# A change to a kernel

A Trainium2 kernel in raw Bass. Each change is traced through the code before it is run; then its result is given, and at the end why.

## The inputs

The reference program's inputs, by name, type and shape:

~~~text
L0_attn_hidden_states: float32 [4, 512, 128]
L0_attn_Wq: float32 [128, 128]
L0_attn_bq: float32 [128]
L0_attn_Wk: float32 [128, 128]
L0_attn_bk: float32 [128]
L0_attn_Wv: float32 [128, 128]
L0_attn_bv: float32 [128]
L0_attn_Wo: float32 [128, 128]
L0_attn_bo: float32 [128]
L0_ffn_Ws1: float32 [128, 512]
L0_ffn_bs1: float32 [512]
L0_ffn_Ws2: float32 [256, 128]
L0_ffn_bs2: float32 [128]
L0_ffn_We1: float32 [12, 128, 768]
L0_ffn_be1: float32 [12, 768]
L0_ffn_We2: float32 [12, 384, 128]
L0_ffn_be2: float32 [12, 128]
L0_ffn_Wr: float32 [128, 12]
L0_ffn_br: float32 [12]
L1_attn_W_in: float32 [128, 684]
L1_attn_W_out: float32 [256, 128]
L1_attn_dt_bias: float32 [4]
L1_attn_D_param: float32 [4]
L1_attn_Bn_g: float32 [64]
L1_attn_Bn_b: float32 [64]
L1_attn_Cn_g: float32 [64]
L1_attn_Cn_b: float32 [64]
L1_ffn_router_w: float32 [128, 8]
L1_ffn_w1: float32 [8, 128, 512]
L1_ffn_b1: float32 [8, 512]
L1_ffn_w2: float32 [8, 512, 128]
L1_ffn_b2: float32 [8, 128]
L1_ffn_gamma: float32 [8, 128]
L1_ffn_beta: float32 [8, 128]
~~~

## The kernel

This version passes the check below. Parts that the changes do not touch are left out, as marked.

~~~python
import concourse.bass as bass
from concourse import mybir
from contextlib import ExitStack
import math
FP32 = mybir.dt.float32
BF16 = mybir.dt.bfloat16
FP16 = mybir.dt.float16
I32 = mybir.dt.int32
ALU = mybir.AluOpType
ACT = mybir.ActivationFunctionType
AX = mybir.AxisListType.X
P = 128
D = 128
BATCH, SEQ = 4, 512
TOK = BATCH * SEQ
TILES = TOK // P
TPB = SEQ // P
HEADS, HD = 16, 8
HALF = 64
# ... lines 20 to 23 left out
QK_ROWS = HD * len(Q_PARTS)
MAX_PARTS = 3
ROUND_MAGIC = 12582912.0
class Semaphores:
    def __init__(self, nc):
        self.nc, self.all = nc, []
    def new(self, name):
        self.all.append(self.nc.alloc_semaphore(name=name))
        return self.all[-1]
# ... lines 33 to 35 left out
class Signal:
    def __init__(self, ctx, nc, name):
        self.sem = ctx.new(name)
# ... lines 39 to 43 left out
class Chain:
    def __init__(self, ctx, nc, eng, name):
        self.eng, self.sem, self.n = eng, ctx.new(name), 0
# ... lines 47 to 50 left out
    def loose(self, ins):
        ins.then_inc(self.sem, 1)
        self.n += 1
# ... lines 54 to 61 left out
def stage_begin(nc, m, ctx, A):
    def sg(name):
        return Signal(ctx, nc, "proj_" + name)
# ... lines 65 to 76 left out
    bank = m["bank"]
# ... lines 78 to 81 left out
    with nc.Block() as block:
        @block.gpsimd
        def _(pool):
            g = nc.gpsimd
            def select(t, pattern, base, mult, fill, op, signal):
                signal(g.affine_select(out=t, in_=t, compare_op=op, fill=fill, base=base, pattern=pattern,
                                       channel_multiplier=mult))
# ... lines 89 to 99 left out
            filled(g.iota(m["iota_e"][:, :, :], pattern=[[0, TILES], [1, 12]], base=0, channel_multiplier=0,
                          allow_small_or_imprecise_dtypes=True))
            filled(g.iota(m["iota_j"][:, :], pattern=[[1, m["iota_j"].shape[1]]], base=0, channel_multiplier=0,
                          allow_small_or_imprecise_dtypes=True))
            pool.wait_ge(filled.sem, filled.n)
            select(m["identb"][:, :], [[-1, P]], 0, 1, 1.0, ALU.not_equal, done)
            edge, twin, _ = band_parts(m)
# ... lines 107 to 120 left out
        def _(pe):
            pe.wait_ge(ident_made.sem, 1)
            pe.wait_ge(w_in, 16 * 6)
            for i in range(4):
                last = nc.tensor.transpose(bank(7)[:, i * D:(i + 1) * D], m["Wraw"][:, i * D:(i + 1) * D], m["ident"][:, :])
            wT_ps(last)
            def x_t(b):
                pe.wait_ge(x_in[b], 16)
                if b >= 2:
                    pe.wait_ge(xT_sb.sem, b - 1)
                for c in range(TPB):
                    last = nc.tensor.transpose(bank(b % 2)[:, c * P:(c + 1) * P], m["X"][:, b * TPB + c, :], m["ident"][:, :])
                xT_ps(last)
            x_t(0)
            for b in range(BATCH):
                if b + 1 < BATCH:
                    x_t(b + 1)
                if b == 0:
                    pe.wait_ge(wT_sb.sem, 1)
                pe.wait_ge(xT_sb.sem, b + 1)
                xT = m["XT"][:, b * SEQ:(b + 1) * SEQ]
                for i in range(2):
                    if b >= 2:
                        pe.wait_ge(rest.sem, qk(b - 2, i))
                    qk_ps(nc.tensor.matmul(bank(QK_BANKS[i][b % 2]), lhsT=m["WT"][:, i * D:(i + 1) * D], rhs=xT, start=True, stop=True))
                if b >= 1:
                    pe.wait_ge(v_sb.sem, 3 * b)
                for w in range(5):
                    lo, hi = max(0, P * w - HALF), min(SEQ, P * w + HALF)
                    out = (bank(4)[0:HALF, 384:512] if w == 0 else bank(5)[0:HALF, 0:P] if w == 4
                           else bank(4)[:, (w - 1) * P:w * P])
                    last = nc.tensor.matmul(out, lhsT=xT[:, lo:hi], rhs=m["WT"][:, 2 * D:3 * D], start=True, stop=True)
                v_ps(last)
        @block.scalar
        def _(act):
            for b in range(BATCH):
                nc.scalar.dma_start(m["X"][:, b * TPB:(b + 1) * TPB, :],
                                    A["L0_attn_hidden_states"][b].rearrange("(c p) d -> p c d", p=P)).then_inc(x_in[b], 16)
                if b == 0:
                    for i, w in ((2, "Wv"), (3, "Wo")):
                        nc.scalar.dma_start(m["Wraw"][:, i * D:(i + 1) * D], A["L0_attn_" + w]).then_inc(w_in, 16)
            act.wait_ge(wT_ps.sem, 1)
            wT_sb(nc.scalar.copy(m["WT"][:, :], bank(7)))
            def x_copy(b):
                act.wait_ge(xT_ps.sem, b + 1)
                xT_sb(nc.scalar.copy(m["XT"][:, b * SEQ:(b + 1) * SEQ], bank(b % 2)))
            def heads(b, i):
                act.wait_ge(qk_ps.sem, qk(b, i))
                head(nc.scalar.activation(PARTS[i][:, b, 0, :], bank(QK_BANKS[i][b % 2]), ACT.Identity, bias=m["bqk"][:, i:i + 1]))
            def middles(b, i):
                act.wait_ge(rest.sem, qk(b, i))
                middle(nc.scalar.copy(PARTS[i][:, b, 1, :], m["rest"][:, i, :]))
            x_copy(0)
            act.wait_ge(b_in, 16 * 4)
            for b in range(BATCH):
                heads(b, 0)
                if b + 1 < BATCH:
                    x_copy(b + 1)
                heads(b, 1)
                middles(b, 0)
                middles(b, 1)
        @block.vector
        def _(dve):
# ... lines 184 to 219 left out
        def _(sp):
            for i, w in enumerate(("Wq", "Wk")):
                for odd in range(2):
                    sp.dma_start(m["Wraw"][HALF * odd:HALF * (odd + 1), i * D:(i + 1) * D],
                                 A["L0_attn_" + w].rearrange("(g o d) n -> o d g n", o=2, d=HD)[odd]).then_inc(w_in, 16)
            sp.dma_start(m["shared_row"][:, :], A["L0_ffn_bs2"].rearrange("(o n) -> o n", o=1).to_broadcast([12, D])).then_inc(bias[0], 16)
            load_biases(sp, m, A["L0_ffn_be1"], A["L0_ffn_be2"], bias[0])
            for i, name in enumerate(("bq", "bk")):
                for odd in range(2):
                    sp.dma_start(m["bqk"][HALF * odd:HALF * (odd + 1), i:i + 1],
                                 A["L0_attn_" + name].rearrange("(g o d x) -> o d g x", o=2, d=HD, x=1)[odd],
                                 allow_slow_non_contiguous=True).then_inc(b_in, 16)
            for name in ("bv", "bo"):
                sp.dma_start(m[name][:, :], A["L0_attn_" + name].rearrange("(o n) -> o n", o=1).to_broadcast([P, D])).then_inc(rows_in, 16)
            place_biases(sp, m, 0, *bias)
            sp.wait_ge(band_made.sem, 2)
            sp.dma_start(m["band"][HALF:P, 0:256], m["band"][0:HALF, 0:256]).then_inc(band_in, 16)
            sp.wait_ge(krep_ones.sem, 1)
            for i in range(2):
                sp.wait_ge(head.sem, qk(0, i))
                replicate(sp, m, 0, m["replicated"][0], i, 0)
            load_shared0(sp, A, m, m["shared0"])
            biases_placed(sp, *bias)
            sp.wait_ge(band_in, 16)
# ... lines 244 to 263 left out
def split_biases(v, dve, m, l, link, loaded, split, moved, zeroed, shared_row=None):
# ... lines 265 to 285 left out
def replicate(sp, m, b, sem, i, part, first=0, end=HEADS):
    dst, which = ((m["qrep"], Q_PARTS), (m["krep"], K_PARTS))[i]
    rows = [r for r in range(len(which)) if which[r] == part]
# ... lines 289 to 299 left out
def stage_attention(nc, m, ctx, A):
    def sg(name):
        return Signal(ctx, nc, "att_" + name)
# ... lines 303 to 308 left out
    bank = m["bank"]
# ... lines 310 to 352 left out
    with nc.Block() as block:
        @block.tensor
        def _(pe):
            def free(unit):
                i = number[unit]
                if i >= 3:
                    kind, b, k = units[i - 3]
# ... lines 360 to 363 left out
            def maxima(b, i):
# ... lines 365 to 370 left out
                for g in range(2):
                    for s in range(2):
# ... lines 373 to 375 left out
                        for o in range(2):
                            rows = slice(HALF * o, HALF * o + QK_ROWS)
# ... lines 378 to 381 left out
                if j in (0, TPB - 1):
                    s, c0 = (0, 0) if j == 0 else (1, P)
                    for o in range(2):
                        rows = slice(HALF * o, HALF * (o + 1))
                        nc.tensor.matmul(out[HALF * s:HALF * (s + 1), o, :, c0:c0 + HALF], lhsT=twin[rows, 0:HALF], rhs=full[rows, :, :],
                                         start=False, stop=False, skip_group_check=True)
                for o in range(2):
                    rows = slice(HALF * o, HALF * (o + 1))
# ... lines 390 to 401 left out
            def scores_t(b, i):
# ... lines 403 to 410 left out
                for g in range(2):
                    for o in range(2):
                        rows = slice(HALF * o, HALF * o + QK_ROWS + MAX_PARTS)
# ... lines 414 to 444 left out
                cT_ps(nc.tensor.transpose(bank(7)[:, 0:P], m["ctx"][:, n % 2, :], m["ident"][:, :]))
# ... lines 446 to 488 left out
        def _(dve):
# ... lines 490 to 513 left out
                ctx_sb(v.tensor_tensor(m["ctx"][:, n % 2, :].rearrange("p (h d) -> p h d", h=HEADS), o[:, :, 0:HD],
                                       bcast_last(m["rden"][:, :], HD), ALU.mult))
# ... lines 516 to 518 left out
                r_sb(v.tensor_tensor(m["R"][:, n, :], bank(7)[:, P:2 * P], m["R"][:, n, :], ALU.add))
# ... lines 520 to 528 left out
                xb_sb(v.tensor_tensor(m["R"][:, tiles, :], m["X"][:, tiles, :], bcast_mid(m["bo"][:, :], TPB), ALU.add))
# ... lines 530 to 561 left out
        def _(act):
# ... lines 563 to 612 left out
        def _(pool):
            def other_part(i, part, first=0, end=HEADS):
                replicate(nc.gpsimd, m, 1, m["replicated_rest"][1], i, part, first, end)
            other_part(0, 1)
            pool.wait_ge(mT_sb.sem, 1)
            place_half(nc.gpsimd, 0, 0, 1, placed_odd[0])
            other_part(1, 1, 0, 1)
            pool.wait_ge(mT_sb.sem, 2)
            place_half(nc.gpsimd, 0, 1, 1, placed_odd[1])
            other_part(1, 1, 1)
            other_part(0, 2)
            other_part(1, 2)
            for b in range(BATCH):
                for w in range(WINDOWS):
                    keys = HALF if w in (0, 4) else P
                    n = b * WINDOWS + w
                    for quad in range(QUADS):
                        pool.wait_ge(exped.sem, n * QUADS + quad + 1)
                        t = m["PT"][0:keys, n % 3, 4 * quad:4 * quad + 4, :]
                        if w >= 1:
                            last = nc.gpsimd.affine_select(out=t[:, :, 0:P], in_=t[:, :, 0:P], compare_op=ALU.is_ge, fill=0.0,
                                                           base=0, pattern=[[0, 4], [1, P]], channel_multiplier=-1)
                        if w <= 3:
                            last = nc.gpsimd.affine_select(out=t[:, :, P:2 * P], in_=t[:, :, P:2 * P], compare_op=ALU.is_ge,
                                                           fill=0.0, base=HALF if w == 0 else 0,
                                                           pattern=[[0, 4], [-1, P]], channel_multiplier=1)
                        masked(last)
        @block.sync
        def _(sp):
            def place(b, j):
                sp.wait_ge(mT_sb.sem, b * TPB + j + 1)
                place_half(sp, b, j, 0, placed[b][j])
                if not by_two(b, j):
                    place_half(sp, b, j, 1, placed[b][j])
# ... lines 647 to 656 left out
            place(0, 0)
            first_parts(1, 1, 0, 1)
            place(0, 1)
            first_parts(1, 1, 1)
            first_parts(2, 0)
            place(0, 2)
            first_parts(2, 1)
            place(0, 3)
            other_parts(2)
            place(1, 0)
            place(1, 1)
            place(1, 2)
# ... lines 669 to 671 left out
            place(1, 3)
            other_parts(3)
            place(2, 0)
            place(2, 1)
            for b in range(1, BATCH):
                replicated(sp, m, b)
            place(2, 2)
            expert_weights(0)
            place(2, 3)
            expert_weights(1)
            for j in range(TPB):
                place(3, j)
# ... lines 684 to 690 left out
def transpose_x(nc, pe, m, x_ps, x_sb, banks):
    for q in range(TILES // 4):
        if q >= 2:
            pe.wait_ge(x_sb.sem, q - 1)
        for c in range(4):
            last = nc.tensor.transpose(m["bank"](banks[q % 2])[:, c * P:(c + 1) * P], m["X"][:, 4 * q + c, :], m["ident"][:, :])
        x_ps(last)
def copy_xt(nc, act, m, x_ps, x_sb, banks):
    for q in range(TILES // 4):
# ... lines 700 to 705 stand in the diff
        return Signal(ctx, nc, f"moe{layer}_" + name)
    glu = shared = layer == 0
    slots_n = SLOTS[layer]
    KN = 2 * TILES
    KC = HID // P
    UPC = 2 * KC if glu else KC
    UP = UPC * P
    WIDE = UP + UPC
    SIDE = 1 if glu else 2
    spread, rooted, inverted, normed, cast = sg("spread"), sg("rooted"), sg("inverted"), sg("normed"), sg("cast")
    xT_ps, xT_sb, l_ps, picked, c_ps = sg("xT_ps"), sg("xT_sb"), sg("l_ps"), sg("picked"), sg("c_ps")
    gap, gexp, hots, i_ps, token, tables = sg("gap"), sg("gexp"), sg("hots"), sg("i_ps"), sg("token"), sg("tables")
    sh_ps, sh_act, prod, base_ps, base_sb = sg("sh_ps"), sg("sh_act"), sg("prod"), sg("base_ps"), sg("base_sb")
    spilled = ctx.new(f"moe{layer}_spilled")
    down_loaded = ctx.new(f"moe{layer}_down_loaded")
    bT_ps, bias_sb, w_sb = sg("bT_ps"), sg("bias_sb"), sg("w_sb")
    x_ps, x_sb, g_ps, h_ps, gelu, act_sb = sg("x_ps"), sg("x_sb"), sg("g_ps"), sg("h_ps"), sg("gelu"), sg("act_sb")
    y_ps, y_sb, res_sb, moments, scatter = sg("y_ps"), sg("y_sb"), sg("res_sb"), sg("moments"), sg("scatter")
    loaded = [ctx.new(f"moe{layer}_loaded{i}") for i in range(slots_n)]
    stored = [ctx.new(f"moe{layer}_stored{i}") for i in range(slots_n)]
    act_done = act_sb if glu else gelu
    y_read = y_sb if glu else res_sb
    x_used = x_ps if glu else res_sb
    per_tile = 1 if glu else KC
    bank = m["bank"]
# ... lines 731 to 749 left out
    with nc.Block() as block:
        @block.tensor
        def _(pe):
# ... lines 753 to 758 left out
            def counts():
                pe.wait_ge(picked.sem, 1)
                if layer == 0:
# ... lines 762 to 768 left out
            def inverse():
                pe.wait_ge(hots.sem, 1)
                for i in range(KN):
                    last = nc.tensor.matmul(bank(3)[:, 0:NT], lhsT=m["lo_hot"][:, :, i], rhs=m["hi_hot"][:, 1, 0:NT, i],
# ... lines 773 to 795 left out
            def x_t(t):
                pe.wait_ge(loaded[t % slots_n], 16 * (t // slots_n + 1))
# ... lines 798 to 837 left out
                    last = nc.tensor.transpose(bank(T_BANKS[q])[:, n % 4 * P:(n % 4 + 1) * P], m["X"][:, n, :], m["ident"][:, :])
# ... lines 839 to 897 left out
        def _(act):
# ... lines 899 to 923 left out
            def activate(t):
                act.wait_ge((g_ps if glu else h_ps).sem, t + 1)
# ... lines 926 to 931 left out
                src, dst, first = (g_bank(t), m["gate"], KC) if glu else (a_bank(t), m["act_sb"], 0)
# ... lines 933 to 936 left out
            def y_copy(t):
                act.wait_ge(y_ps.sem, t + 1)
                if t >= slots_n:
                    act.wait_ge(stored[t % slots_n], 16 * (t // slots_n))
                y_sb(nc.scalar.copy(m["y_sb"][:, t % slots_n, :], y_bank(t)))
# ... lines 942 to 947 left out
            for t in range(2, NT):
                if t + 2 < NT:
                    x_copy(t + 2)
                activate(t)
                if glu:
                    y_copy(t - 2)
            if glu:
                y_copy(NT - 2)
                y_copy(NT - 1)
        @block.vector
        def _(dve):
            v = nc.vector
            link = Chain(ctx, nc, dve, f"moe{layer}_chain")
# ... lines 961 to 963 left out
            link.loose(v.tensor_tensor(less, bcast_mid(m["iota_j"][:, 0:E], E), bcast_last(m["iota_j"][:, 0:E], E), ALU.is_lt))
# ... lines 965 to 967 left out
            for n in range(TILES):
                normed(v.tensor_scalar(m["X"][:, n, :], m["R"][:, n, :], m["mv"][:, n, 0:1], m["rstd"][:, n:n + 1], ALU.subtract, ALU.mult))
# ... lines 970 to 977 left out
            for k in range(2):
                top = m["top"][:, k, :]
                link(v.tensor_reduce(top, L, AX, ALU.max))
                link(v.tensor_tensor(EQ, L, bcast_last(top, E), ALU.is_equal))
                link(v.scalar_tensor_tensor(VAL, EQ, -100.0, iota_e, ALU.mult, ALU.add))
                link(v.tensor_reduce(m["first"][:, :], VAL, AX, ALU.min))
                link(v.tensor_tensor(OH[k], VAL, bcast_last(m["first"][:, :], E), ALU.is_equal))
# ... lines 985 to 1003 left out
            link(v.tensor_scalar(m["base"][:, 0:E], start, float(P), None, ALU.mult))
            link(v.tensor_tensor(OFF, cum, bcast_mid(m["base"][:, 0:E], TILES), ALU.add))
            both, oh = m["both"][:, :, 0:TILES * E], m["oh"][:, :, 0:TILES * E]
            link(v.tensor_tensor(both, oh, bcast_mid(m["rt"][3][:, 0:TILES * E], 2), ALU.mult))
# ... lines 1008 to 1014 stand in the diff
            link.loose(v.tensor_copy(hi16, hi))
            link(v.scalar_tensor_tensor(lo16, hi, -float(P), posf, ALU.mult, ALU.add))
            dve.wait_ge(tables.sem, 2)
            hot = m["hi_hot"][:, :, 0:NT, :]
            link.loose(v.tensor_tensor(m["lo_hot"][:, :, :], m["iota_ji"][:, :, :], bcast_mid(lo16, P), ALU.is_equal))
            link(v.tensor_tensor(hot[:, 0, :, :], m["iota_ji"][:, 0:NT, :], bcast_mid(hi16, NT), ALU.is_equal))
            hots(v.tensor_tensor(hot[:, 1, :, :], hot[:, 0, :, :], bcast_mid(m["ids"][:, :], NT), ALU.mult))
            if shared:
# ... lines 1023 to 1030 left out
            cmp = m["cmp"][0:1, 0:NT * E].rearrange("p (j e) -> p j e", e=E)
            link(v.tensor_tensor(cmp, bcast_mid(m["start"][0:1, 0:E], NT), bcast_last(m["iota_j"][0:1, 0:NT], E), ALU.is_le))
            link(v.tensor_reduce(m["eidf"][0:1, 0:NT], cmp, AX, ALU.add))
# ... lines 1034 to 1040 stand in the diff
                    dve.wait_ge(h_ps.sem, t - DEPTH + 1)
                    dve.wait_ge(gelu.sem, KC * (t - DEPTH + 1))
                    if glu:
                        dve.wait_ge(act_sb.sem, t - DEPTH + 1)
                w_sb(v.tensor_copy(m["W1s"][:, t % DEPTH, :], wide[:, bass.ds(e * WIDE, WIDE)]))
            def multiply(t):
# ... lines 1047 to 1051 left out
                for c in range(KC):
                    ins = v.scalar_tensor_tensor(m["act_sb"][:, t % DEPTH, c * P:(c + 1) * P], a_bank(t)[:, c * P:(c + 1) * P],
# ... lines 1054 to 1056 left out
            def residual(t):
                dve.wait_ge(y_ps.sem, t + 1)
                if t >= slots_n:
                    dve.wait_ge(stored[t % slots_n], 16 * (t // slots_n))
                res_sb(v.tensor_tensor(m["y_sb"][:, t % slots_n, 0:D], y_bank(t), m["xin"][:, t % slots_n, :], ALU.add))
            def row_moments(t):
                dve.wait_ge(res_sb.sem, t + 1)
                moments(v.bn_stats(m["bn"][:, t % TILES, :], m["y_sb"][:, t % slots_n, 0:D]))
            def row_spread(t):
                dve.wait_ge(moments.sem, t + 1)
                scatter(v.bn_aggr(m["y_sb"][:, t % slots_n, D:D + 2], m["bn"][:, t % TILES, :]))
            def scaled(t):
                dve.wait_ge(scatter.sem, t + 1)
                row = m["y_sb"][:, t % slots_n, 0:D]
                y_sb(v.scalar_tensor_tensor(row, row, m["y_sb"][:, t % slots_n, D:D + 1], m["gamma"][:, bass.ds(expert[t] * D, D)],
                                            ALU.subtract, ALU.mult))
            def base(q):
                dve.wait_ge(base_ps.sem, q + 1)
                base_sb(v.tensor_tensor(m["R"][:, 4 * q:4 * q + 4, :], bank(BASE_BANKS[q]).rearrange("p (t d) -> p t d", t=4),
                                        m["X"][:, 4 * q:4 * q + 4, :], ALU.add))
            dve.wait_ge(bias_sb.sem, 1)
            weights(0)
            if shared:
# ... lines 1080 to 1082 left out
                for q in range(4):
                    base(q)
            else:
                weights(1)
            for t in range(NT + 3):
                if not glu and 2 <= t < NT + 2:
                    residual(t - 2)
                if t + 2 < NT:
                    weights(t + 2)
                if glu and t < NT:
                    multiply(t)
                if not glu and 2 <= t < NT + 2:
                    row_moments(t - 2)
                    row_spread(t - 2)
                    scaled(t - 2)
# ... lines 1098 to 1110 stand in the diff
                    pool.wait_ge(loaded[(t - 2) % slots_n], 16 * ((t - 2) // slots_n + 1))
# ... lines 1112 to 1150 stand in the diff
            for n in range(TILES):
                last = nc.tensor.transpose(bank(n // 4)[0:E, n % 4 * P:(n % 4 + 1) * P], m["wb"][:, n * E:(n + 1) * E], m["ident"][:, :])
                if n % 4 == 3:
                    wT_ps(last)
            for q in range(4):
                pe.wait_ge(wT_sb.sem, q + 1)
                for n in range(4 * q, 4 * q + 4):
# ... lines 1158 to 1187 stand in the diff
                link(v.reciprocal(m["rs"][:, :, a:b], m["rs"][:, :, a:b]))
# ... lines 1189 to 1195 stand in the diff
                agg(v.bn_aggr(m["mv"][:, n, :], m["bn"][:, n, :]))
            def variance(g):
                a, b = groups[g]
                dve.wait_ge(agg.sem, b)
                spread(v.tensor_scalar(m["std"][:, a:b], m["mv"][:, a:b, 1], 1e-5, None, ALU.add))
            def normalise(g):
                a, b = groups[g]
                dve.wait_ge(rooted.sem, g + 1)
                link(v.reciprocal(m["rstd"][:, a:b], m["root"][:, a:b]))
                for n in range(a, b):
                    done(v.tensor_scalar(m["X"][:, n, :], m["R"][:, n, :], m["mv"][:, n, 0:1], m["rstd"][:, n:n + 1],
                                         ALU.subtract, ALU.mult))
            for q in range(4):
                dve.wait_ge(base_ps.sem, q + 1)
                link(v.tensor_tensor(m["R"][:, 4 * q:4 * q + 4, :], bank(4 + q).rearrange("p (t d) -> p t d", t=4),
                                     m["X"][:, 4 * q:4 * q + 4, :], ALU.add))
            for g, (a, b) in enumerate(groups):
# ... lines 1213 to 1218 left out
            normalise(len(groups) - 1)
            dve.wait_ge(done.sem, TILES)
        @block.scalar
        def _(act):
            nc.scalar.preload_act_table(ACT.Sqrt)
            for q in range(4):
                act.wait_ge(wT_ps.sem, q + 1)
                wT_sb(nc.scalar.copy(m["wT"][:, q * 512:(q + 1) * 512], bank(q)[0:E, :]))
            for g, (a, b) in enumerate(groups):
                act.wait_ge(var_in.sem, 2 * (g + 1))
                root(nc.scalar.activation(m["rs"][:, :, a:b], m["rs"][:, :, a:b], ACT.Sqrt))
                act.wait_ge(spread.sem, g + 1)
                rooted(nc.scalar.activation(m["root"][:, a:b], m["std"][:, a:b], ACT.Sqrt))
# ... lines 1232 to 1237 stand in the diff
            sp.wait_ge(stored, 16 * len(groups))
INNER = 256
# ... lines 1240 to 1247 left out
Z_BANKS = (5, 7)
X_BANKS = ((4, 6), (4, 6), (4, 6), (2, 3))
# ... lines 1250 to 1256 stand in the diff
    centred, squared, v_in, v_pow = (sg(x) for x in ("centred", "squared", "v_in", "v_pow"))
    filled, made, s_in, s_exp, s_ln, t_exp = (sg(x) for x in ("filled", "made", "s_in", "s_exp", "s_ln", "t_exp"))
    ac, av, sh_ps, sh_sb, ph_ps, cum_ps, F_sb = (sg(x) for x in ("ac", "av", "sh_ps", "sh_sb", "ph_ps", "cum_ps", "F_sb"))
    e_sb, eF_sb, parts, pT_ps, pT_sb, turn, angle, trig = (sg(x) for x in ("e_sb", "eF_sb", "parts", "pT_ps", "pT_sb", "turn", "angle", "trig"))
    coefs, affine, dotted, skipped, rotated = (sg(x) for x in ("coefs", "affine", "dotted", "skipped", "rotated"))
    t_ps, t_sb, l_ps, e_ps, g_ps, decay, wgt, cts = (sg(x) for x in ("t_ps", "t_sb", "l_ps", "e_ps", "g_ps", "decay", "wgt", "cts"))
    xae, xs, xab = sg("xae"), sg("xs"), sg("xab")
    st_ps, st_sb, y_ps, yg, o_ps, r_sb = sg("st_ps"), sg("st_sb"), sg("y_ps"), sg("yg"), sg("o_ps"), sg("r_sb")
    win, rest = ctx.new("ss_win_loaded"), ctx.new("ss_loads")
    m["load1"] = ctx.new("layer1_loads")
    m["load1_n"] = 16 * 5
    bias = bias_signals(nc, ctx, 1)
    bank = m["bank"]
# ... lines 1270 to 1278 left out
    def of_pair(q):
        b, c = divmod(2 * q, TPB)
# ... lines 1281 to 1289 left out
    def y_bank(i):
        return bank(5 + 2 * (i % 2))
    with nc.Block() as block:
        @block.sync
        def _(sp):
            sp.dma_start(m["Win"][:, :], A["L1_attn_W_in"]).then_inc(win, 16)
            load_biases(sp, m, A["L1_ffn_b1"], A["L1_ffn_b2"], bias[0])
            sp.dma_start(m["Wout"][:, :, :], A["L1_attn_W_out"].rearrange("(c p) d -> p c d", p=P)).then_inc(rest, 16)
            def row(dst, src):
                sp.dma_start(dst, src.rearrange("(o n) -> o n", o=1).to_broadcast([P, src.shape[0]])).then_inc(rest, 16)
            row(m["dtb"][:, 0:NH], A["L1_attn_dt_bias"])
            row(m["Dp"][:, :], A["L1_attn_D_param"])
            row(m["lng"][:, 0, :], A["L1_attn_Bn_g"])
            row(m["lng"][:, 1, :], A["L1_attn_Cn_g"])
            row(m["lnb"][:, 0, :], A["L1_attn_Bn_b"])
            row(m["lnb"][:, 1, :], A["L1_attn_Cn_b"])
            place_biases(sp, m, 1, *bias)
            sp.wait_ge(done.sem, TILES)
            for dst, src in ((m["Wr1"][:, :], A["L1_ffn_router_w"]),
                             (m["gamma"][:, :], A["L1_ffn_gamma"].rearrange("(o e) d -> o (e d)", o=1).to_broadcast([P, 8 * D])),
                             (m["beta"][:, :], A["L1_ffn_beta"]),
                             (m["W1x"][:, :, 0:512], A["L1_ffn_w1"].rearrange("e p h -> p e h")),
                             (m["w2"][:, :, :], A["L1_ffn_w2"].rearrange("e (c p) d -> p (e c) d", p=P))):
                sp.dma_start(dst, src).then_inc(m["load1"], 16)
            biases_placed(sp, *bias)
            sp.wait_ge(rest, 16 * 7)
        @block.gpsimd
        def _(pool):
# ... lines 1318 to 1330 stand in the diff
                pool.wait_ge(v_in.sem, b + 1)
                var = m["var"][:, of_batch(b), :]
# ... lines 1333 to 1344 left out
            def select(t, pattern, base, fill, op):
                made(g.affine_select(out=t, in_=t, compare_op=op, fill=fill, base=base, pattern=pattern, channel_multiplier=1))
# ... lines 1347 to 1391 left out
            for i in range(TILES):
                c, b = divmod(i, BATCH)
# ... lines 1394 to 1413 left out
        def _(pe):
# ... lines 1415 to 1422 left out
                    last = nc.tensor.transpose(bank(b % 2)[:, c * P:(c + 1) * P], m["X"][:, b * TPB + c, :], m["ident"][:, :])
# ... lines 1424 to 1428 left out
                    last = nc.tensor.transpose(bank(1 - half)[:, c % 2 * P:(c % 2 + 1) * P], m["X"][:, n, :], m["ident"][:, :])
# ... lines 1430 to 1505 left out
                        last = nc.tensor.matmul(out[o * HP:(o + 1) * HP, :], lhsT=m["S"][:, b, (c - 1) % 2, h * HP:(h + 1) * HP],
                                                rhs=m["CTs"][:, i % 2, h, :], start=False, stop=True, skip_group_check=True)
# ... lines 1508 to 1574 left out
        def _(act):
# ... lines 1576 to 1638 left out
            for i, dst in enumerate(("eT", "eD")):
# ... lines 1640 to 1668 left out
        @block.vector
        def _(dve):
            v = nc.vector
            link = Chain(ctx, nc, dve, "ss_chain")
            def tile(n):
                for k in range(2):
                    i = 2 * n + k
# ... lines 1676 to 1682 stand in the diff
            def variance(tiles):
                dve.wait_ge(agg.sem, tiles.stop)
                spread(v.tensor_scalar(m["std"][:, tiles], m["mv"][:, tiles, 1], 1e-5, None, ALU.add))
# ... lines 1686 to 1689 left out
            def scale_rows(tiles):
                for n in range(tiles.start, tiles.stop):
                    done(v.tensor_scalar(m["X"][:, n, :], m["R"][:, n, :], m["mv"][:, n, 0:1], m["rstd"][:, n:n + 1],
# ... lines 1693 to 1734 left out
            for n in range(TILES):
                tile(n)
                b, c = divmod(n, TPB)
# ... lines 1738 to 1761 left out
            link(v.tensor_tensor(m["sp"][:, :, :], PJs[:, :, DT0 - B0:TR0 - B0], bcast_mid(m["dtb"][:, :], TILES), ALU.add))
# ... lines 1763 to 1768 left out
            link(v.scalar_tensor_tensor(m["sp"][:, :, :], m["sp"][:, :, :], 0.0, m["sq"][:, :, :], ALU.max, ALU.add))
# ... lines 1770 to 1806 left out
            def state(i):
                c, b = divmod(i, BATCH)
# ... lines 1809 to 1818 left out
                    last = v.scalar_tensor_tensor(dst[:, cols], m["S"][:, b, (c - 1) % 2, cols], m["eT"][0:NS, i, h:h + 1], src[:, cols],
                                                  ALU.mult, ALU.add)
# ... lines 1821 to 1827 left out
            def residual(i):
                n = ORDER[i]
                dve.wait_ge(o_ps.sem, i + 1)
                r_sb(v.tensor_tensor(m["R"][:, n, :], y_bank(i)[:, INNER:INNER + D], m["X"][:, n, :], ALU.add))
# ... lines 1832 to 1840 left out
            for i in range(TILES):
                c, b = divmod(i, BATCH)
# ... lines 1843 to 1864 left out
def build(nc, A, out):
    NT0, NT1 = 43, 39
    m = {}
    top = ExitStack()
    with top:
        made = {}
        def alloc(scope, **shapes):
            for name, (shape, dt) in shapes.items():
                made[name] = made.get(name, 0) + 1
                m[name] = scope.enter_context(nc.sbuf_tensor(f"{name}_{made[name]}", shape, dt))
# ... lines 1875 to 1877 left out
        alloc(top, ident=([P, P], FP32), identb=([P, P], BF16), tri=([P, P], FP32), tri_strict=([P, P], FP32),
              ones=([P, P], FP32), ones3=([P, P], BF16), trib=([P, P], BF16), onesb=([P, P], BF16), band=([P, 512], BF16), causal=([P, 4, P], BF16),
              iota_e=([P, TILES, 12], FP32), iota_j=([P, P], FP32),
              X=([P, TILES, D], FP32), R=([P, TILES, D], FP32),
              bn=([P, TILES, 6], FP32), mv=([P, TILES, 2], FP32), std=([P, TILES], FP32), root=([P, TILES], FP32),
# ... lines 1883 to 1893 stand in the diff
            m["G"] = [scope.enter_context(nc.sbuf_tensor(f"gathered{l}_{k}", [P, TILES, D + 2 * l], FP32)) for k in range(2)]
        layer0 = ExitStack()
        with layer0:
# ... lines 1897 to 1902 left out
            with ExitStack() as att:
                alloc(att, WT=([P, 4 * D], FP32), bv=([P, D], FP32), bo=([P, D], FP32), Vext=([P, 20, HEADS, HD + 1], FP32),
                      qrep=([P, 3, 8, SEQ], BF16), krep=([P, 3, 8, SEQ], BF16))
                with ExitStack() as proj:
                    alloc(proj, Wraw=([P, 4 * D], FP32), bqk=([P, 2], FP32), rest=([P, 2, SEQ], FP32), XT=([P, TOK], FP32))
# ... lines 1908 to 1913 left out
            def tiles(scope, l):
                width = D + 2 * l
                alloc(scope, XT=([P, TOK], FP32), xin=([P, SLOTS[l], D], FP32), xTt=([P, DEPTH, P], FP32), gate=([P, DEPTH, 384], FP32),
                      act_sb=([P, DEPTH, 512], FP32), W1s=([P, DEPTH, 774 if l == 0 else 516], FP32), y_sb=([P, SLOTS[l], width], FP32))
                alloc(scope, cmp=([1, NT0 * 12], FP32), hi=([P, 2 * TILES], FP32), lo16=([P, 2 * TILES], FP16), hi16=([P, 2 * TILES], FP16),
                      ids=([P, 2 * TILES], FP16), iota_ji=([P, P, 2 * TILES], FP16), lo_hot=([P, P, 2 * TILES], FP16),
                      hi_hot=([P, 2, NT0, 2 * TILES], FP16),
                      token=([P, NT0], I32))
                alloc(scope, oh=([P, 2, TILES * 12], FP32), pick=([P, TILES * 12], BF16), less=([P, 12, 12], FP32), part=([P, 12, 12], FP32),
                      both=([P, 2, TILES * 12], FP32))
                m["rt"] = [scope.enter_context(nc.sbuf_tensor(f"route{l}_tmp{i}", [P, TILES * 12], FP32)) for i in range(4)]
            with ExitStack() as moe:
                tiles(moe, 0)
                with ExitStack() as both:
                    alloc(both, sh_gate=([P, 2, TOK], FP32), sh_act=([P, 2, TOK], FP32))
                    stage_moe(nc, m, sems, 0, 12, 1.5, NT0, 384, m["Wr0"], m["br"], m["We2"])
        sems.close()
        sems = Semaphores(nc)
        with ExitStack() as layer1:
            alloc(layer1, Wr1=([P, 8], FP32), W1x=([P, 8, 516], FP32), b1rows=([32, P], FP32), w2=([P, 32, D], FP32), beta=([8, D], FP32), gamma=([P, 8 * D], FP32))
            m["bias3"][1] = layer1.enter_context(nc.sbuf_tensor("bias3_1", [P, 8 * D], BF16))
            with ExitStack() as ssm:
                alloc(ssm, Win=([P, PROJ], FP32), Wout=([P, 2, D], FP32), dtb=([P, 2 * NH], FP32), Dp=([P, NH], FP32),
                      lng=([P, 2, NS], FP32), lnb=([P, 2, NS], FP32), PJx=([P, TILES, INNER], FP32),
                      sz=([P, 2, TOK], FP32), sel=([P, 2 * TILES], BF16), FT=([6 * TILES, NH, P], BF16),
# ... lines 1939 to 1941 left out
                alloc(ssm, XT=([P, TOK], FP32), be=([8, D], FP32), be_parts=([8, 3, D], BF16),
# ... lines 1943 to 1951 left out
                rows = [g[:, :, :].rearrange("p t d -> p (t d)") for g in m["G"]]
                m["Ex"], m["W"] = (rows[0][:, i * 1024:(i + 1) * 1024].rearrange("p (i h t) -> p i h t", i=2, h=NH) for i in range(2))
                m["S"] = rows[1][0:NS, :].rearrange("p (b i x) -> p b i x", b=BATCH, i=2)
                stage_state_space(nc, m, sems, A)
            with ExitStack() as moe:
                tiles(moe, 1)
                alloc(moe, wb=([P, TILES * 8], FP32), wT=([8, TOK], FP32), rs=([P, 2, TILES], FP32))
                stage_moe(nc, m, sems, 1, 8, 1.0, NT1, 512, m["Wr1"], None, m["w2"])
                rows_back(moe, 1)
                stage_combine(nc, m, sems, out)
def kernel(**inputs):
# ... lines 1963 to 1968 left out
    for name in inputs:
        a = _np.ascontiguousarray(inputs[name])
        arrays[f"in_{name}"] = a
        args[name] = nc.dram_tensor(f"in_{name}", a.shape, _mybir.dt.from_np(a.dtype), kind="ExternalInput").ap()
    out = nc.dram_tensor("out_dram", (BATCH, SEQ, D), _mybir.dt.float32, kind="ExternalOutput").ap()
# ... lines 1974 to 1976 left out
~~~

## The check

Each version is built for the chip and then run in the instruction-level simulator with its race detector on. The run must end, and the outputs must be finite and agree with the reference within bounds. A version can fail by a data race, a semaphore race, a deadlock, NaN or inf, wrong values, a read of memory that it has not written, or a refusal by the build. The simulator fills memory that was never written with NaN and refuses most reads of bytes that still belong to an earlier tile.

## Change 1, to the kernel above

~~~diff
--- before.py
+++ after.py
@@ -700,6 +700,8 @@
         act.wait_ge(x_ps.sem, q + 1)
         x_sb(nc.scalar.copy(m["XT"][:, q * 512:(q + 1) * 512], m["bank"](banks[q % 2])))
 SLOTS = (5, 8)
+HALF_ROWS = TOK + 1
+ROWS = TOK + HALF_ROWS
 DEPTH = 3
 def stage_moe(nc, m, ctx, layer, E, tau, NT, HID, Wr, br, W2):
     def sg(name):
@@ -1008,7 +1010,6 @@
             link(v.tensor_reduce(m["posf"][:, :, :], both.rearrange("p k (t e) -> p k t e", e=E), AX, ALU.add))
             posf = m["posf"][:, :, :].rearrange("p k n -> p (k n)")
             hi, lo16, hi16 = m["hi"][:, :], m["lo16"][:, :], m["hi16"][:, :]
-            link.loose(v.tensor_copy(m["posi"][:, :], posf))
             link(v.tensor_scalar(hi, posf, (P - 1) / -2.0, 1.0 / P, ALU.add, ALU.mult))
             link(v.tensor_scalar(hi, hi, ROUND_MAGIC, None, ALU.add))
             link(v.tensor_scalar(hi, hi, ROUND_MAGIC, None, ALU.subtract))
@@ -1034,7 +1035,7 @@
             link(v.tensor_scalar(m["eidf"][0:1, 0:NT], m["eidf"][0:1, 0:NT], 1.0, None, ALU.subtract))
             link(v.tensor_copy(m["eid"][0:1, 0:NT], m["eidf"][0:1, 0:NT]))
             dve.wait_ge(i_ps.sem, 1)
-            token(v.tensor_copy(m["token"][:, 0:NT], bank(3)[:, 0:NT]))
+            token(v.tensor_scalar(m["token"][:, 0:NT], bank(3)[:, 0:NT], float(TOK), None, ALU.add))
             def weights(t):
                 e = expert[t] = dve.value_load(m["eid"][0:1, t:t + 1], min_val=0, max_val=E - 1)
                 if t >= DEPTH:
@@ -1098,13 +1099,13 @@
         @block.gpsimd
         def _(pool):
             pool.wait_ge(normed.sem, TILES)
-            tables(nc.gpsimd.iota(m["ids"][:, :], pattern=[[0, 2], [P, TILES]], base=0, channel_multiplier=1,
+            tables(nc.gpsimd.iota(m["ids"][:, :], pattern=[[HALF_ROWS, 2], [P, TILES]], base=-TOK, channel_multiplier=1,
                                   allow_small_or_imprecise_dtypes=True))
             tables(nc.gpsimd.iota(m["iota_ji"][:, :, :], pattern=[[1, P], [0, KN]], base=0, channel_multiplier=0,
                                   allow_small_or_imprecise_dtypes=True))
-            pool.wait_ge(spilled, 16 * 4)
+            pool.wait_ge(spilled, 16 * 9)
             pool.wait_ge(token.sem, 1)
-            for t in range(NT):
+            def gather(t):
                 if t >= slots_n:
                     pool.wait_ge(x_used.sem, t - slots_n + 1)
                 if t >= 2:
@@ -1112,39 +1113,51 @@
                 nc.gpsimd.indirect_dma_start(
                     out=m["xin"][:, t % slots_n, :], out_offset=None, in_=m["x_dram"][layer][:, :],
                     in_offset=bass.IndirectOffsetOnAxis(ap=m["token"][:, t:t + 1], axis=0)).then_inc(loaded[t % slots_n], 16)
+            def put_back(t):
+                pool.wait_ge(y_sb.sem, t + 1)
+                nc.gpsimd.indirect_dma_start(
+                    out=m["y_dram"][layer][:, :], out_offset=bass.IndirectOffsetOnAxis(ap=m["token"][:, t:t + 1], axis=0),
+                    in_=m["y_sb"][:, t % slots_n, :], in_offset=None).then_inc(stored[t % slots_n], 16)
+            behind = 9 if glu else 8
+            for t in range(NT + behind):
+                if t < NT:
+                    gather(t)
+                if t >= behind:
+                    put_back(t - behind)
             for i in range(slots_n):
                 pool.wait_ge(loaded[i], 16 * len(range(i, NT, slots_n)))
+                pool.wait_ge(stored[i], 16 * len(range(i, NT, slots_n)))
         @block.sync
         def _(sp):
-            rows = m["x_dram"][layer].rearrange("(c p) d -> p c d", p=P)
+            def rows(k):
+                return m["x_dram"][layer][k * HALF_ROWS:k * HALF_ROWS + TOK, :].rearrange("(c p) d -> p c d", p=P)
             for q in range(4):
                 sp.wait_ge(normed.sem, 4 * (q + 1))
-                sp.dma_start(rows[:, 4 * q:4 * q + 4, :], m["X"][:, 4 * q:4 * q + 4, :]).then_inc(spilled, 16)
+                for k in range(2):
+                    sp.dma_start(rows(k)[:, 4 * q:4 * q + 4, :], m["X"][:, 4 * q:4 * q + 4, :]).then_inc(spilled, 16)
+            sp.dma_start(m["x_dram"][layer][TOK:HALF_ROWS, :], m["X"][0:1, 0, :]).then_inc(spilled, 16)
             if shared:
                 sp.dma_start(m["We2"][:, :, :], m["We2_dram"].rearrange("e (c p) d -> p (e c) d", p=P)).then_inc(down_loaded, 16)
                 sp.wait_ge(down_loaded, 16)
-            sp.wait_ge(spilled, 16 * 4)
-            for t in range(NT):
-                sp.wait_ge(y_sb.sem, t + 1)
-                sp.dma_start(m["y_dram"][layer][t * P:(t + 1) * P, :], m["y_sb"][:, t % slots_n, :]).then_inc(stored[t % slots_n], 16)
-            for i in range(slots_n):
-                sp.wait_ge(stored[i], 16 * len(range(i, NT, slots_n)))
+            sp.wait_ge(spilled, 16 * 9)
 def choice_weights(v, link, m):
     link(v.tensor_scalar(m["w"][:, 0, :], m["gexp"][:, :], 1.0, None, ALU.add))
     link(v.reciprocal(m["w"][:, 0, :], m["w"][:, 0, :]))
     link(v.tensor_tensor(m["w"][:, 1, :], m["w"][:, 0, :], m["gexp"][:, :], ALU.mult))
+def load_back(sp, m, layer, a, b, sem):
+    for k in range(2):
+        rows = m["y_dram"][layer][k * HALF_ROWS + a * P:k * HALF_ROWS + b * P, :].rearrange("(c p) d -> p c d", p=P)
+        sp.dma_start(m["G"][k][:, a:b, :], rows).then_inc(sem, 16)
 def stage_combine(nc, m, ctx, out_dram):
     layer = 1
     E = 8
-    landed = [ctx.new(f"comb{layer}_landed{i}") for i in range(8)]
     agg, var_in, root, spread, rooted, done = (Signal(ctx, nc, f"comb{layer}_" + x) for x in
                                                ("agg", "var_in", "root", "spread", "rooted", "done"))
     wT_ps, wT_sb, base_ps = (Signal(ctx, nc, f"comb{layer}_" + x) for x in ("wT_ps", "wT_sb", "base_ps"))
     bank = m["bank"]
     stored = ctx.new(f"comb{layer}_stored")
     groups = [(0, 4), (4, 8), (8, 12), (12, 14), (14, 16)]
-    def place(n, k):
-        return 2 * n + k
+    landed = [ctx.new(f"comb{layer}_landed{g}") for g in range(len(groups))]
     with nc.Block() as block:
         @block.tensor
         def _(pe):
@@ -1158,30 +1171,13 @@
                     last = nc.tensor.matmul(bank(4 + q)[:, n % 4 * P:(n % 4 + 1) * P], lhsT=m["wT"][:, n * P:(n + 1) * P],
                                             rhs=m["beta"][:, :], start=True, stop=True)
                 base_ps(last)
-        @block.gpsimd
-        def _(pool):
-            for n in range(TILES):
-                for k in range(2):
-                    i = place(n, k)
-                    if i >= 2:
-                        pool.wait_ge(landed[(i - 2) % 8], 16 * ((i - 2) // 8 + 1))
-                    nc.gpsimd.indirect_dma_start(
-                        out=m["G"][k][:, n, :], out_offset=None, in_=m["y_dram"][layer][:, :],
-                        in_offset=bass.IndirectOffsetOnAxis(ap=m["posi"][:, k * TILES + n:k * TILES + n + 1], axis=0)).then_inc(landed[i % 8], 16)
-            for i in range(8):
-                pool.wait_ge(landed[i], 16 * 4)
         @block.vector
         def _(dve):
             v = nc.vector
             link = Chain(ctx, nc, dve, f"comb{layer}_chain")
-            def arrived(n, k):
-                i = place(n, k)
-                dve.wait_ge(landed[i % 8], 16 * (i // 8 + 1))
             def scales(g):
                 a, b = groups[g]
-                for n in range(a, b):
-                    for k in range(2):
-                        arrived(n, k)
+                dve.wait_ge(landed[g], 16 * 2)
                 for k in range(2):
                     var_in(v.tensor_scalar(m["rs"][:, k, a:b], m["G"][k][:, a:b, D + 1], 1e-6, None, ALU.add))
                 dve.wait_ge(root.sem, g + 1)
@@ -1189,7 +1185,6 @@
                 link(v.tensor_tensor(m["rs"][:, :, a:b], m["rs"][:, :, a:b], m["w"][:, :, a:b], ALU.mult))
             def tile(n):
                 for k in range(2):
-                    arrived(n, k)
                     scale = m["rs"][:, k, n:n + 1]
                     link(v.scalar_tensor_tensor(m["R"][:, n, :], m["G"][k][:, n, 0:D], scale, m["R"][:, n, :], ALU.mult, ALU.add))
                 link(v.bn_stats(m["bn"][:, n, :], m["R"][:, n, :]))
@@ -1232,6 +1227,8 @@
         @block.sync
         def _(sp):
             o = out_dram.rearrange("b (c p) d -> p (b c) d", p=P)
+            for g, (a, b) in enumerate(groups):
+                load_back(sp, m, layer, a, b, landed[g])
             for a, b in groups:
                 sp.wait_ge(done.sem, b)
                 sp.dma_start(o[:, a:b, :], m["X"][:, a:b, :]).then_inc(stored, 16)
@@ -1250,7 +1247,7 @@
 def stage_state_space(nc, m, ctx, A):
     def sg(name):
         return Signal(ctx, nc, "ss_" + name)
-    landed = [ctx.new(f"ss_landed{i}") for i in range(8)]
+    landed = [ctx.new(f"ss_landed{b}") for b in range(BATCH)]
     gexp, agg, spread, rooted, powered, done = (sg(x) for x in ("gexp", "agg", "spread", "rooted", "powered", "done"))
     x_ps, x_sb, last_sb, b_ps, p_sb, z_ps, z_sb = (sg(x) for x in ("x_ps", "x_sb", "last_sb", "b_ps", "p_sb", "z_ps", "z_sb"))
     in_ps, in_sb = sg("in_ps"), sg("in_sb")
@@ -1318,13 +1315,6 @@
             g = nc.gpsimd
             filled(g.memset(m["minus_half"][:, :], -0.5))
             filled(g.memset(m["half_pi"][:, :], math.pi / 2))
-            for i in range(2 * TILES):
-                n, k = divmod(i, 2)
-                if i >= 2:
-                    pool.wait_ge(landed[(i - 2) % 8], 16 * ((i - 2) // 8 + 1))
-                g.indirect_dma_start(
-                    out=m["G"][k][:, n, :], out_offset=None, in_=m["y_dram"][0][:, :],
-                    in_offset=bass.IndirectOffsetOnAxis(ap=m["posi"][:, k * TILES + n:k * TILES + n + 1], axis=0)).then_inc(landed[i % 8], 16)
             def reciprocal_root(tiles):
                 powered(g.tensor_tensor(m["rstd"][:, tiles], m["std"][:, tiles], m["minus_half"][:, 0:tiles.stop - tiles.start], ALU.pow))
             def unit_root(b):
@@ -1676,7 +1666,7 @@
                     if i == 2 * TILES - 1:
                         dve.wait_ge(powered.sem, 1)
                         scale_rows(LATE)
-                    dve.wait_ge(landed[i % 8], 16 * (i // 8 + 1))
+                    dve.wait_ge(landed[n // TPB], 16 * 2)
                     link(v.scalar_tensor_tensor(m["R"][:, n, :], m["G"][k][:, n, 0:D], m["w"][:, k, n:n + 1], m["R"][:, n, :], ALU.mult, ALU.add))
                 link(v.bn_stats(m["bn"][:, n, :], m["R"][:, n, :]))
                 agg(v.bn_aggr(m["mv"][:, n, :], m["bn"][:, n, :]))
@@ -1883,11 +1873,10 @@
               rstd=([P, TILES], FP32), flag=([1, 4], BF16),
               top=([P, 2, TILES], FP32), first=([P, TILES], FP32), gap=([P, TILES], FP32), gexp=([P, TILES], FP32),
               cnt=([P, 12], FP32), start=([P, 12], FP32), base=([P, 12], FP32), posf=([P, 2, TILES], FP32),
-              w=([P, 2, TILES], FP32), posi=([P, 2 * TILES], I32),
+              w=([P, 2, TILES], FP32),
               eidf=([1, NT0], FP32), eid=([1, NT0], I32))
-        m["x_dram"] = [nc.dram_tensor(f"token_rows{l}", [TOK, D], FP32, kind="Internal").ap() for l in range(2)]
-        m["y_dram"] = [nc.dram_tensor(f"expert_rows{l}", [nt * P, w], FP32, kind="Internal").ap()
-                       for l, nt, w in ((0, NT0, D), (1, NT1, D + 2))]
+        m["x_dram"] = [nc.dram_tensor(f"token_rows{l}", [ROWS, D], FP32, kind="Internal").ap() for l in range(2)]
+        m["y_dram"] = [nc.dram_tensor(f"expert_rows{l}", [ROWS, w], FP32, kind="Internal").ap() for l, w in ((0, D), (1, D + 2))]
         m["bias3"] = [None, None]
         m["We2_dram"] = A["L0_ffn_We2"]
         def rows_back(scope, l):
~~~

### Trace

1. The diff, hunk by hunk.
- `HALF_ROWS = TOK + 1` is 2049 and `ROWS` is 4097.
- `posi` loses its writer.
- `token` becomes `tensor_scalar` adding 2048 on `bank(3)`.
- The `ids` iota gets stride 2049 and base -2048. The `spilled` wait goes from 64 to 144, and the gather becomes a function.
- `put_back` on the Pool queue scatters `y_sb` into `y_dram` through `token`, with a lag of 9 or 8. The sync queue spills X twice plus one row and loses its stores.
- `load_back` is new. `stage_combine` gets five `landed` semaphores, loses its Pool block and gains calls on sync.
- `stage_state_space` gets four `landed` semaphores, loses the Pool gathers, and its vector wait changes.
- `build` drops `posi` and resizes `x_dram` and `y_dram`.

2. Are the new ids exact in FP16? For k=0, value = 128n + p - 2048, from -2048 (n=0, p=0) to -1 (n=15, p=127). For k=1, value = 2049 + 128n + p - 2048, from 1 to 2048. FP16 holds every integer up to magnitude 2048, so both halves are exact. An unfilled slot sums to 0. After `float(TOK)` is added, k=0 gives rows 0..2047, an empty slot gives 2048, and k=1 gives 2049..4096. All are inside 4097 rows, and no real choice collides with the filler row.

3. Is the new `token` write legal? `v.tensor_scalar(m["token"][:, 0:NT], bank(3)[:, 0:NT], float(TOK), None, ALU.add)` has one PSUM input on the vector engine, an immediate and an I32 output in SBUF. The Trainium skill allows VectorE one PSUM tensor input. It comes after `dve.wait_ge(i_ps.sem, 1)`, and the fp32 values up to 4096 convert exactly.

4. Spill. For q=0..3 two DMAs go to `rows(k)`, 8 in all, covering rows 0..2047 and 2049..4096. `x_dram[TOK:HALF_ROWS, :]` takes `X[0:1, 0, :]`, one row of 128 values on each side. That makes 9 DMAs, so 144 is reached only when all have landed, and both waits ask for `16 * 9`. Each source is behind `normed`. Every row that a gather can read is therefore written first.

5. Can moving the stores behind the gathers lock layer 0? Slots 5, `behind` 9. Trips 0..8 only gather. Gather(5) needs `x_used` 1, the transpose of tile 0. Gather(9) needs 5, then `put_back(0)` waits `y_sb` 1. The scalar queue at t=7 runs `x_copy(9)`, `activate(7)`, `y_copy(5)`, and `y_copy(5)` waits `stored[0]` at 16, which comes from `put_back(0)`. That follows gather(9), which `x_copy(9)` needed anyway. A middle trip: `y_copy(20)` needs `put_back(15)`, after gather(24), and `x_copy(24)` stands just before it. The last: t=51 runs `put_back(42)` after `y_copy(42)`, which needs `put_back(37)` at t=46, where no gather stands in front. The printed lines give no cycle. The PE order is left out.

6. Layer 1: slots 8, `behind` 8. `residual(8)` waits `stored[0]` at 16. `put_back(0)` stands after gather(8), which needs `res_sb` 1, that is `residual(0)`. Then `put_back(0)` needs `scaled(0)`, at vector trip 2, ahead of `residual(8)` at trip 10. The last residual, u=38, needs `put_back(30)` after gather(38), which needs `residual(30)`. This also advances.

7. Do the scatters race? `put_back(t)` and `put_back(t+1)` write `y_dram` with no wait of one on the other. Filled slots have distinct rows. Empty slots in both would write row 2048, and the Trainium skill says nothing orders DMAs across the engines. No later read uses that row: `load_back` covers 0..2047 and 2049..4096. The data is harmless, but a detector that objects to the row is possible, depending on the routing and on how it treats indirect destinations. It stays open as a possible fault.

8. `stage_combine`: the sync queue calls `load_back(sp, m, layer, a, b, landed[g])` for five groups, two DMAs of 16 each on `landed[g]`. `scales` waits `16 * 2`, which only both loads together reach. `tile` lost its `arrived` call; whether each group's `tile` follows its `scales` stands in left-out lines 1213 to 1218. The loads come before the sync queue's waits on `done`, so nothing blocks them.

9. `stage_state_space`. The removed Pool loop was the writer of `m["G"][k][:, n, :]` for layer 0, and its `.then_inc(landed[i % 8], 16)` incremented `landed`. The new list is `[ctx.new(f"ss_landed{b}") for b in range(BATCH)]`, and the vector queue now runs `dve.wait_ge(landed[n // TPB], 16 * 2)`. Who increments it? By the pattern of step 8 a `load_back(..., 0, ...)` on some queue is expected.

10. The sync block of this stage is printed whole: `Win`, `load_biases`, `Wout`, seven `row` or `Wout` loads on `rest`, `place_biases`, `sp.wait_ge(done.sem, TILES)`, the five `load1` DMAs, `biases_placed`, the wait on `rest`. None touches `landed`, `G` or `y_dram`. The diff's only call of `load_back` is the one in `stage_combine`.

11. Could a left-out line call it? Left-out lines are unchanged, and `load_back` is a name first defined in this diff, so none of them can. The hunk offsets agree: 1250 to 1247, 1318 to 1315, then 1676 to 1666 and 1883 to 1873. Only the seven removed lines lie between, and nothing was inserted. `landed` is local to the stage, and its increments belonged to the removed loop, which supplied all 32 gathers.

12. Following it: in `tile(0)`, k=0, i=0, the vector queue reaches `dve.wait_ge(landed[0], 32)`. The semaphore is 0 and no instruction raises it. The vector queue is in order, so no `bn_stats`, no `agg`, no `spread`, no `done`. Sync then never gets past `sp.wait_ge(done.sem, TILES)`, and the PE transposes of X have nothing to work on. Even the values are absent: no line copies layer 0's `y_dram` into `G`.

13. Remaining: `posi` leaves `build`. Its printed writer and both printed readers are removed. SBUF shrinks, so space needs no sum.

14. Weighing. The unordered writes to filler row 2048 come earlier in the run but only possibly count as a fault. The missing layer-0 load is certain on every schedule: four semaphores waited for at 32 with no increment. The forecast is a hang in the state-space stage, at the first `landed[0]` wait on the vector queue.

Verdict before the run: it deadlocks (chance of passing: 3 in 100).

### Result

The version failed with a data race.

~~~text
RaceCondition: Single-core race (core 0)
WRITE(expert_rows0) without proper synchronization with prior op WRITE(expert_rows0) that updates moe0_stored4 to 64, but this WRITE only waited on moe0_stored4 >= 48. Both are SDMA packets (numbered per (queue, engine) ring, over the whole run, in the order their producers registered them): prior is packets on SWDGE queue 0 (qPoolDynamic) engines 0,1,2,3,4,5,6,7,8,9,10,11,12,13,14,15 (#78 on engine 0); current is packets on SWDGE queue 0 (qPoolDynamic) engines 8,9,10,11,12,13,14,15 (#82 on engine 0): the two DMAs spray these bytes over their engines differently (or the simulator does not know [cut]
Prior Instruction I-8062 :  PL DMACopy out=[dt.float32@expert_rows0_set:[[128, 4097], [1, 128]]] in=[dt.float32@y_sb_1_set+512:[[640, 128], [1, 128]], dt.int32@token_1_set+19:[[43, 128], [1, 1]], R[Pool_last_index_8060]] queue=qPoolDynamic mode=Copy oob_is_err=True cce_op=AluOpType.bypass single_packet=False ant_dge_precooked=False  update:S[moe0_stored4]+=16
Current Instruction I-8080 :  PL DMACopy out=[dt.float32@expert_rows0_set:[[128, 4097], [1, 128]]] in=[dt.float32@y_sb_1_set+128:[[640, 128], [1, 128]], dt.int32@token_1_set+21:[[43, 128], [1, 1]], R[Pool_last_index_8078]] queue=qPoolDynamic mode=Copy oob_is_err=True cce_op=AluOpType.bypass single_packet=False ant_dge_precooked=False  update:S[moe0_stored1]+=16
~~~

## Trying a fix

Step 7 found it: `put_back(21)` waits for no earlier scatter on `moe0_stored4`; 64 belongs to `put_back(19)`, 48 to `put_back(14)`. The cut message fits filler row 2048. Chaining scatters orders both layers. Steps 9 to 12 found the missing layer-0 `load_back`, mended too.

~~~diff
--- before.py
+++ after.py
@@ -1116,4 +1116,6 @@
             def put_back(t):
                 pool.wait_ge(y_sb.sem, t + 1)
+                if t >= 1:
+                    pool.wait_ge(stored[(t - 1) % slots_n], 16 * ((t - 1) // slots_n + 1))
                 nc.gpsimd.indirect_dma_start(
                     out=m["y_dram"][layer][:, :], out_offset=bass.IndirectOffsetOnAxis(ap=m["token"][:, t:t + 1], axis=0),
@@ -1290,4 +1292,6 @@
         @block.sync
         def _(sp):
+            for b in range(BATCH):
+                load_back(sp, m, 0, b * TPB, (b + 1) * TPB, landed[b])
             sp.dma_start(m["Win"][:, :], A["L1_attn_W_in"]).then_inc(win, 16)
             load_biases(sp, m, A["L1_ffn_b1"], A["L1_ffn_b2"], bias[0])
~~~

Each scatter now follows the full count of its predecessor, so all writes to row 2048 form one chain. The predecessor is already issued on Pool, so the wait adds no cycle. Each `landed[b]` receives two increments of 16, as the vector queue expects, and the loads stand before any sync wait. The remaining risk lies in left-out users of `G` and in faults after the first stop; both seem small. Chance of passing: 82 in 100.

The patched version passed the check.

The patched version passed the check; it was not run on a chip. The added wait cures the race between scatters, and gives up their overlap with one another, full tiles included. "waits for no earlier scatter on `moe0_stored4`" is false: `y_copy(19)` awaited 48, from `put_back(14)`. "all writes to row 2048 form one chain" holds only between tiles: empty slots within one scatter stay unordered. Distinct rows for empty slots would mend both. No run tested `load_back` alone.

## Why change 1 failed

The Trainium skill's DMA page gives the rule: placing two DMAs on one queue does not order their writes, and where their order matters the first one's full completion count must be awaited. The kernel before the change needed no such wait between its stores, since each wrote its own rows, `t * P:(t + 1) * P`.

On a chip this race harms no value: the DMA page orders no two such writes, but `load_back` reads 0..2047 and 2049..4096, never row 2048. Only the checker objects to it.

The trace in hindsight. Step 7 found the pair and then left it as "a possible fault"; step 14 ranked it below the hang because it "only possibly" counts. Harmless bytes are not excused: the check lists a data race as a failure.

The printed numbers make the collision likely. In layer 0, 43 × 128 = 5504 slots hold 4096 choices, so 1408 are empty, in at least 11 tiles. `stored` reaches Pool through `y_copy` only for tiles five or more back. Eleven tiles at least five apart need 51 tiles, and there are 43, so two scatters fewer than five apart must share the filler row.

Steps 9 to 12 are right by the code: nothing raises `landed` in the state-space stage. No run showed that hang, since layer 0's race stops the run first, and the patched version holds both repairs.

To carry over. When a scatter replaces stores to disjoint rows, count how many unfilled slots share a filler row and which earlier scatters the semaphores really order. The checker reports the overlapping writes even if nobody reads that row.
